# A change to a kernel

A Trainium2 kernel in raw Bass. Each change is traced through the code before it is run; then its result is given, and at the end why.

## The inputs

From the reference program:

~~~python
kernel_name = 'mk_sandwich_d2_jaxref_r4_96a8b0'
~~~

The reference program's inputs, by name, type and shape:

~~~text
L0_attn_x: float32 [2, 2048, 256]
L0_attn_w_attn: float32 [768, 256]
L0_attn_w_proj: float32 [256, 256]
L0_ffn_gate_w: float32 [8, 256]
L0_ffn_w1: float32 [8, 256, 704]
L0_ffn_w2: float32 [8, 704, 256]
L0_ffn_w3: float32 [8, 256, 704]
L0_ffn_sw1: float32 [256, 384]
L0_ffn_sw2: float32 [384, 256]
L0_ffn_sw3: float32 [256, 384]
L1_attn_Wq: float32 [256, 256]
L1_attn_Wk: float32 [256, 256]
L1_attn_Wv: float32 [256, 256]
L1_attn_Wo: float32 [256, 256]
L1_attn_G1: float32 [256, 16]
L1_attn_G2: float32 [16, 256]
L1_attn_gamma: float32 [256]
L1_attn_beta: float32 [256]
L1_attn_theta: float32 [16, 1, 16]
L1_ffn_wf: float32 [256, 256]
L1_ffn_uf: float32 [256, 256]
L1_ffn_bf: float32 [256]
L1_ffn_wi: float32 [256, 256]
L1_ffn_ui: float32 [256, 256]
L1_ffn_bi: float32 [256]
L1_ffn_wc: float32 [256, 256]
L1_ffn_uc: float32 [256, 256]
L1_ffn_bc: float32 [256]
L1_ffn_wo: float32 [256, 256]
L1_ffn_uo: float32 [256, 256]
L1_ffn_bo: float32 [256]
L1_ffn_in_c: float32 [256]
~~~

## The kernel

This version passes the check below. Parts that the changes do not touch are left out, as marked.

~~~python
from contextlib import ExitStack, contextmanager
import numpy as np
import concourse.bass as bass
from concourse import mybir
P = 128
F32 = mybir.dt.float32
F16 = mybir.dt.float16
I32 = mybir.dt.int32
ALU = mybir.AluOpType
ACT = mybir.ActivationFunctionType
AX_X = mybir.AxisListType.X
LANES = (0, 1)
# ... lines 13 to 15 left out
BLOCK = 32
# ... lines 17 to 32 left out
def semaphores(nc, phase, names):
    return {n: nc.alloc_semaphore(f"{phase}_{n}") for n in names.split()}
# ... lines 35 to 77 left out
class Loads:
    def __init__(self, nc, name, pairs):
        self.pairs, self.sem = pairs, nc.alloc_semaphore(name)
    def start(self, e):
        for dst, src in self.pairs:
            e.dma_start(dst, src).then_inc(self.sem, 16)
    def wait(self, e):
        e.wait_ge(self.sem, 16 * len(self.pairs))
def build(nc, A, dram):
    T, C = A["x"].shape
    KC = C // P
    NT = T // P
    E, F = A["w13"].shape[0] // (2 * C), A["w13"].shape[1]
    D = C // HEADS
    KF = -(-F // P)
    SPLIT = P // BLOCK
    BLOCKS = (2 * T + E * (BLOCK - 1)) // BLOCK
    MIXED = -(-E * (SPLIT - 1) // SPLIT)
    PAIRS = -(-(BLOCKS - E * (2 * SPLIT - 1)) // (2 * SPLIT))
    ONES = max(E, -(-(BLOCKS - 2 * SPLIT * PAIRS - MIXED * SPLIT) // SPLIT))
    WHOLE = 2 * PAIRS + ONES
# ... lines 99 to 103 left out
    with ExitStack() as keep:
# ... lines 105 to 108 left out
        K, at = {}, 0
        for n, v in lay.items():
            K[n] = consts[:, at:at + v.shape[1]]
            at += v.shape[1]
        logits, weight = sb("logits", [P, NT, E]), sb("weight", [P, 2, NT])
        place, source = sb("place", [P, 2, NT], I32), sb("source", [P, P // BLOCK, SLOTS], I32)
        expert = sb("expert", [P, PAIRS + ONES + MIXED * SPLIT], I32)
        stage = sb("stage", [P, SPLIT, 3 * C])
# ... lines 117 to 127 left out
        with ExitStack() as moe:
            w13 = moe.enter_context(nc.sbuf_tensor("w13", [P, E, KC, 2 * F], F32))
            assert E * KC == pieces and E * KF % pieces == 0
# ... lines 131 to 143 left out
            def then_experts(w2, xa, lead, hb, yb, mb, V):
                return experts(nc, xn1, yg, w13, lane_w, w2, xa, lead, source, expert, W, stage, tables, K, T, C, KC,
# ... lines 146 to 149 left out
            local_and_route(nc, A, moe, Sw, x1, xn1, xn1T, ysh, logits, weight, place, source, expert, K, T, C, KC, NT, E,
                            PAIRS, ONES, MIXED, first, others, shared, later, w13_piece, w2_piece, then_experts, then_attention)
def local_and_route(nc, A, keep, Sw, x1, xn1, xn1T, ysh, logits, weight, place, source, expert, K, T, C, KC, NT, E, PAIRS,
                    ONES, MIXED, first, others, shared, later, w13_piece, w2_piece, then_experts, then_attention):
    assert T <= 4096
    SPLIT = P // BLOCK
    WHOLE, JOBS = 2 * PAIRS + ONES, PAIRS + ONES
# ... lines 157 to 163 left out
    R = 2 * P
# ... lines 165 to 171 left out
    S = semaphores(nc, "wa", f"xa0 xa1 {outs} xno0 xno1 xts0 xts1 w13 set vb_set mv1 rs1 ap1 xnTp xnT k q v k1 km kmg"
                             " qT vb S mx sub exp pTp pTa pTb pv rec yn yTp yT z st2 mv2 ve2 rs2 ln2 xo mv3 rs3 ap3"
                             " x1p x1T ltp lt lgp lg")
    V = semaphores(nc, "sr", "xt0 xt1 xt2 ha hb hc ga gb gT y yo yst0 yst1 w2"
                             " v e0 e1 x0 x1 pt eq hot token rows mm slot spread src")
    lead = [nc.alloc_semaphore(f"lead{L}") for L in LANES]
    with memory(nc, "wa") as (sb, ps):
        wqkv, wp = sb("wqkv", [P, KC, 3 * C]), sb("wp", [P, KC, C])
        keys = Loads(nc, "l_wk", [(wqkv[:, :, C:2 * C], kcn(A["w_attnT"])[:, :, C:2 * C])])
        own = Loads(nc, "l_wa", [(wqkv[:, :, 0:C], kcn(A["w_attnT"])[:, :, 0:C]),
                                 (wqkv[:, :, 2 * C:3 * C], kcn(A["w_attnT"])[:, :, 2 * C:3 * C]), (wp[:], kcn(A["w_projT"]))])
        XA = [sb(f"xa{r}", [P, C]) for r in range(RX)]
        XO = [sb(f"xo{r}", [P, C]) for r in range(RO)]
        B = [{} for L in LANES]
        X1T = [sb(f"x1T{r}", [P, KC, P]) for r in range(4)]
        LT = sb("lt", [P, P])
        for names in ((("xn1", [P, C]), ("km", [P, KC, HC, P]), ("pr", [P, HEADS, WIN]), ("pT", [P, NB, P])),
                      (("xn", [P, C]), ("xnT", [P, KC, P]), ("qT", [P, KC, P]), ("k1", [P, P]), ("mx", [P, HEADS]),
                       ("rec", [P, HEADS]), ("yn", [P, C]), ("yT", [P, KC, P]), ("zn", [P, C]),
                       ("vb", [P, 2, NB, 2, D + 1]))):
            for L, d in enumerate(B):
                d |= {n: sb(f"{n}{L}", z) for n, z in names}
        for L, d in enumerate(B):
            d["ln1"], d["ln2"], d["ln3"] = Norm(sb, f"lna{L}"), LayerNorm(sb, f"lnb{L}"), Norm(sb, f"lnc{L}")
        bS, bP, bY = ps("S", [P, KC, 512]), ps("P", [P, 2, 512]), ps("Y", [P, 512])
        bxk, bqv, bZ = ps("xk", [P, 512]), ps("qv", [P, 512]), ps("Z", [P, 512])
    w2 = keep.enter_context(nc.sbuf_tensor("w2", [P, E * (A["w2"].shape[0] // E // P), C], F32))
    xa = [keep.enter_context(nc.sbuf_tensor(f"slot_xa{L}", [P, C], F32)) for L in LANES]
    bA, bB, bC, bR, pfx, ptot, psrc = bqv, bxk, bS[:, 0], bS[:, 1], bP[:, 0], bP[:, 1], bY
    pspread = bY[:, P:P + SPLIT * SLOTS].rearrange("p (a n) -> p a n", a=SPLIT)
    with memory(nc, "sr") as (sb, ps):
        sw1, sw3, sw2 = (Sw[n] for n in ("sw1", "sw3", "sw2"))
        XT = [Sw[f"xt{r}"] for r in range(3)]
        GT, YO = ([Sw[f"{n}{L}"] for L in LANES] for n in ("g", "yo"))
        m1, m2, top = sb("m1", [P, NT]), sb("m2", [P, NT]), sb("top", [P, NT])
        eq, ex = sb("eq", [P, NT, E]), sb("ex", [P, NT, E])
        pick = [sb("pick0", [P, NT, E]), sb("pick1", [P, NT, E])]
        rest, rs, dm = sb("rest", [P, NT, E]), sb("rs", [P, NT]), sb("dm", [P, NT])
        mask, inc, pos = sb("mask", [P, E, NT]), sb("inc", [P, E * NT]), sb("pos", [P, E, NT])
        tot = sb("tot", [P, E * NT])
        bi, blk, cum, first_row = sb("bi", [P, E], I32), sb("blk", [P, E]), sb("cum", [P, E]), sb("first", [P, E])
        pair_ends, one_ends = sb("pair_ends", [P, E + 1]), sb("one_ends", [P, E + 1])
        own_rows, rest_blk, rest_cum = sb("own_rows", [P, E]), sb("rest_blk", [P, E]), sb("rest_cum", [P, E])
        jump, end_rows, jump2 = sb("jump", [P, E]), sb("end_rows", [P, E]), sb("jump2", [P, E])
        past, past2 = (b[:].rearrange("p t e -> p (t e)").rearrange("p (e t) -> p e t", e=E) for b in (eq, rest))
        cmp, se = sb("cmp", [P, max(PAIRS, MIXED * SPLIT), E]), sb("se", [P, max(PAIRS, MIXED * SPLIT)])
        pi, row, slot = sb("pi", [P, NT], I32), sb("row", [P, 2, NT]), sb("slot", [P, 2, NT])
        hot = [{"r": sb(f"r_is{L}", [P, Q, P], F16), "s": sb(f"slot_is{L}", [P, Q, SLOTS], F16)} for L in range(3)]
        token, slot_token = sb("token", [P, Q]), sb("slot_token", [P, SLOTS])
        flat = mask[:].rearrange("p e t -> p (e t)")
    ex_tensor, ex_vector, ex_scalar, ex_gpsimd, ex_sync, X = then_experts(
        w2, xa, lead, [bP[:, 0], bP[:, 1], bqv, bxk], [bY, bZ], [bS[:, 0], bS[:, 1]], V)
    keep.close()
    S |= {"first": first.sem, "keys": keys.sem, "own": own.sem, "others": others.sem, "shared": shared.sem}
    cleared = [*S.values(), *V.values()]
    for sem in cleared:
        nc.release_semaphore(sem)
    la_tensor, la_vector, la_scalar, la_gpsimd, la_sync, Z = then_attention(X)
    S3 = bS[:].rearrange("p r (h k) -> p (r h) k", k=WIN)
# ... lines 231 to 236 stand in the diff
    def hot_groups(q):
        n = (q - FIRST_HOT) * 6 - 1
        return tuple(range(max(a, 0), min(a + 3, G)) for a in (n - 3, n)) if 0 <= n + 3 and n - 3 < G else ((), ())
    def row0(g):
        return g // HALF * (T // 2) + g % HALF * R
    def pair_at(b):
        return b // 2 % 2 * 4 + b // 4 * 2 + b % 2
    def by_half(xn):
        return xn[:].rearrange("p (c k) -> p k c", k=KC)
    def load_tokens(e, g):
        if g >= 3:
            e.wait_ge(V["hc"], g - 2)
        for L in LANES:
            e.wait_ge(S[f"xts{L}"], 16 * (row0(g) // R + 1))
        e.dma_start(XT[g % 3][:], kcn(xn1T)[:, :, row0(g):row0(g) + R]).then_inc(V[f"xt{g % 3}"], 16)
    def store_shared(e, g):
        e.wait_ge(V["yo"], g + 1)
        e.dma_start(ysh[row0(g):row0(g) + R, :].rearrange("(q p) c -> p q c", p=P),
                    YO[g % 2][:]).then_inc(V[f"yst{g % 2}"], 16)
    def sync(e):
        for s in range(STEPS):
            for i in tile(s, 0, NT):
                if i >= 2:
                    e.wait_ge(S["ap1"], i - 1)
                if i >= RX:
                    e.wait_ge(S["xo"], i - RX + 1)
                e.dma_start(XA[i % RX][:], rows(A["x"], i)).then_inc(S[f"xa{i % 2}"], 16)
                if i >= 2 and i % 2 == 0 or i == NT - 1:
                    for dst, src in w13_piece((i - 1) // 2):
                        e.dma_start(dst, src).then_inc(S["w13"], 16)
                if i == 3:
                    shared.start(e)
                if i == 5:
                    later.start(e)
            for i in tile(s, 7, NT):
                e.wait_ge(S["ap3"], i + 1)
                e.dma_start(rows(xn1, i), B[i % 2]["xn1"][:]).then_inc(S[f"xno{i % 2}"], 16)
            for i in tile(s, 8, NT):
                e.wait_ge(S["x1T"], i + 1)
                e.dma_start(kcn(xn1T)[:, :, i * P:(i + 1) * P], X1T[i % 4][:]).then_inc(S[f"xts{i % 2}"], 16)
            for i in tile(s, 5, NT):
                e.wait_ge(S["xo"], i + 1)
                e.dma_start(rows(x1, i), XO[i % RO][:]).then_inc(S[f"out{i % RO}"], 16)
            if s == NT:
                for g in range(3):
                    load_tokens(e, g)
            if s == NT + 4:
                load_tokens(e, 3)
        load_tokens(e, 4)
        e.wait_ge(S["w13"], 48 * (NT // 2))
        for r in range(RO):
            e.wait_ge(S[f"out{r}"], 16 * (NT // RO))
        for L in LANES:
            e.wait_ge(S[f"xno{L}"], 16 * (NT // 2))
            e.wait_ge(S[f"xts{L}"], 16 * (NT // 2))
        e.wait_ge(S["lg"], NT // 4)
        for q in range(EARLY, NG + 2):
            for p in range((q - EARLY) * 2, min((q - EARLY + 1) * 2, PIECES)):
# ... lines 295 to 302 left out
        ex_sync(e, 0, JOBS - 2)
        la_sync(e, True)
        ex_sync(e, JOBS - 2, JOBS)
# ... lines 306 to 348 left out
    def spread(e):
        e.wait_ge(V["slot"], 1)
        for a in range(SPLIT):
            for b in range(SPLIT):
# ... lines 353 to 355 left out
    def tensor(e):
        first.wait(e)
        for s in range(STEPS):
# ... lines 359 to 373 left out
            for i in tile(s, 4, NT):
# ... lines 375 to 380 left out
                for b in range(NB):
                    at = pair_at(b)
                    for w in range(2):
                        o = e.matmul(Y[64 * w:64 * w + 64, at * 34:(at + 1) * 34],
                                     d["pT"][:, b, 64 * w:64 * w + 64],
                                     d["vb"][:, w, at].rearrange("p h d -> p (h d)"), start=True, stop=True)
# ... lines 387 to 427 left out
            for i in tile(s, 2, NT):
# ... lines 429 to 439 left out
                else:
                    own.wait(e)
# ... lines 442 to 499 left out
    def vector(e):
# ... lines 501 to 535 left out
        def count():
# ... lines 537 to 543 left out
            cut(blk[:], 2 * SPLIT, PAIRS, pair_ends)
            then(e.tensor_scalar(jump[:], own_rows[:], float(2 * P), None, ALU.mult))
            then(e.tensor_copy(blk[:], rest_blk[:]))
            cut(blk[:], SPLIT, ONES, one_ends)
# ... lines 548 to 578 left out
        def owners():
            for ends_e, at, n in ((pair_ends[:, 1:E + 1], 0, PAIRS), (one_ends[:, 1:E + 1], PAIRS, ONES),
                                  (rest_cum[:], JOBS, MIXED * SPLIT)):
                then(e.tensor_tensor(cmp[:, 0:n], bc(ends_e, 1, n), bc(K["slot"][:, 0:n], 2, E), ALU.is_le))
                then(e.tensor_reduce(se[:, 0:n], cmp[:, 0:n], AX_X, ALU.add))
                then(e.tensor_scalar(expert[:, at:at + n], se[:, 0:n], float(E - 1), None, ALU.min))
# ... lines 585 to 667 left out
        for q in range(EARLY, NG + 1):
# ... lines 669 to 686 left out
            if q == FIRST_HOT + 3:
                e.wait_ge(V["spread"], 1)
                e.tensor_scalar(source[:], pspread, float(SPLIT), K["quarter"], ALU.mult, ALU.add).then_inc(V["src"], 1)
# ... lines 690 to 694 left out
    def scalar(e):
# ... lines 696 to 709 left out
        own.start(e)
# ... lines 711 to 769 left out
            if s == NT + 4:
                shared_rows(0)
            if s == THIRD:
                silu(EARLY)
        for q in range(EARLY, NG + 1):
            for g in tile(q, 0, NG):
                if g > EARLY:
                    silu(g)
            if q == NG:
                e.wait_ge(V["src"], 1)
                e.wait_ge(S["w13"], 48 * (NT // 2))
                e.wait_ge(V["y"], NG - 1)
                ex_scalar(e, "first")
            shared_rows(q - 1)
            if q == FIRST_HOT + 2:
                e.wait_ge(V["x0"], 1)
                e.activation(ex[:], ex[:], ACT.Exp).then_inc(V["e0"], 1)
                e.wait_ge(V["x1"], 1)
                e.activation(dm[:], dm[:], ACT.Exp).then_inc(V["e1"], 1)
        e.wait_ge(V["yo"], NG)
        for L in LANES:
            e.wait_ge(V[f"yst{L}"], 16 * (NG // 2))
        ex_scalar(e, "main")
        la_scalar(e, True)
        ex_scalar(e, "last")
        la_scalar(e, False)
    def gpsimd(e):
        e.memset(B[1]["vb"][:], 0.0).then_inc(S["set"], 1)
        first.wait(e)
        for s in range(STEPS):
            for i in tile(s, 5, NT):
                ln_rstd(e, S, 2, i, B[i % 2]["ln2"], K["half"])
            for i in tile(s, 2, NT):
                d = B[i % 2]
                e.wait_ge(S["k1"], i + 1)
                if i >= 2:
                    e.wait_ge(S["S"], i - 1)
                e.tensor_tensor(d["km"][:, 1], bc(d["k1"][:], 1, HC), bc(K["head_of_16"], 2, P),
                                ALU.mult).then_inc(S["kmg"], 1)
            for i in tile(s, 5, NT):
                e.wait_ge(S["ln2"], i + 1)
                if i >= RO:
                    e.wait_ge(S[f"out{i % RO}"], 16 * (i // RO))
                    e.wait_ge(S["ap3"], i - RO + 1)
                e.tensor_tensor(XO[i % RO][:], B[i % 2]["zn"][:], XA[i % RX][:], ALU.add).then_inc(S["xo"], 1)
            for i in tile(s, 1, NT):
                norm_scale(e, S, "1", i, B[i % 2]["ln1"], K["half"], 3)
            for i in tile(s, 6, NT):
                norm_scale(e, S, "3", i, B[i % 2]["ln3"], K["half"], 3)
        for m in range(G):
            d = hot[m % 3]
            e.wait_ge(V["eq"], m + 1)
            if m >= 2:
                e.wait_ge(V["token"], m // 2)
            e.tensor_tensor(d["s"][:], d["s"][:], bc(token[:], 2, SLOTS), ALU.mult).then_inc(V["hot"], 1)
            if m % 2:
                e.wait_ge(V["hot"], m + 1)
                e.tensor_scalar(token[:], token[:], float(Q * P), None, ALU.add).then_inc(V["token"], 1)
# ... lines 828 to 843 stand in the diff
        block.scalar(scalar)
        block.vector(vector)
        block.gpsimd(gpsimd)
        block.tensor(tensor)
    finish(nc, {f"ex_{n}": v for n, v in X.items()} | {f"la_{n}": v for n, v in Z.items()})
def shared_space(W, space, A, C, KC):
    KF, EW, R, lane = A["sw1"].shape[1] // P, A["gateT"].shape[1], 2 * P, space.shape[1] // 2
    for at, names in ((0, (("gateT", KC, EW), ("xt1", KC, R), ("xt2", KC, R), ("g0", KF, R))),
                      (lane, (("xt0", KC, R), ("g1", KF, R), ("yo0", 2, C), ("yo1", 2, C)))):
        for name, k, n in names:
            W[name] = space[:, at:at + k * n].rearrange("p (k n) -> p k n", k=k)
            at += k * n
        assert at <= 2 * lane
TWO_PI = 2 * np.pi
TURN_HI = 6.28125
TURN_MID = float(np.float32(round((TWO_PI - TURN_HI) * 2 ** 21) / 2 ** 21))
TURN_LO = float(TWO_PI - TURN_HI - TURN_MID)
TO_INT = 1.5 * 2 ** 23
PI_BELOW = float(np.nextafter(np.float32(np.pi), np.float32(0)))
def stage_views(stage, A, names):
    flat, at, views = stage[:].rearrange("p j n -> p (j n)"), 0, {}
    for name, a in names:
        k, n = A[a].shape[0] // P, A[a].shape[1]
        views[name] = chunks(flat[:, at:at + k * n], k)
        at += k * n
    assert at <= flat.shape[1]
    return views
def mixed_space(W, C, KC, KF, F):
    a, b = (W[n][:].rearrange("p k n -> p (k n)") for n in ("wqk", "wvg"))
    return {"g": a[:, 0:F], "yo": a[:, 0:C], "xT": chunks(a[:, F:F + KC * P], KC),
            "gT": chunks(b[:, 0:KF * P], KF), "xa": b[:, KF * P:KF * P + C]}
def experts(nc, xn1, yg, w13, lane_w, w2, xa, lead, source, expert, W, stage, tables, K, T, C, KC, E, PAIRS, ONES, MIXED, F,
            later, wide, hb, yb, mb, V):
    KF = -(-F // P)
    FULL = F // P
    JOBS = PAIRS + ONES
    SLOTS = 2 * PAIRS + ONES
    assert F % P == 64 and KF == UNITS
    S = semaphores(nc, "ex", "xT h si g y yo yst wa wb"
                             " pos ang trnq trn hi mid lo ahead red cs cst"
                             " mpad mxa mxT mst mread mh0 mh1 msi0 msi1 mg0 mg1 mgTp mgTa mgTb my myo myst")
    S |= {f"xa{L}": lead[L] for L in LANES}
    NG = 2 * ((T // 2 - LATE // 2 * P) // (2 * P))
    RING, R = 7, 2 * P
    with memory(nc, "ex") as (sb, _):
        flat = lane_w[:].rearrange("p l k f -> p (l k f)")
        lanes = flat[:, 0:RING * KC * R].rearrange("p (r k n) -> p r k n", r=RING, k=KC)
        at = RING * KC * R
        gT = [sb("gT", [P, KF, R])[:], flat[:, at:at + KF * R].rearrange("p (k n) -> p k n", k=KF)]
        at += KF * R
        xT = [sb("xT", [P, KC, R])[:], flat[:, at:at + KC * R].rearrange("p (k n) -> p k n", k=KC)]
        assert at + KC * R <= flat.shape[1]
        yo = sb("yo", [P, 2, C])
        SPLIT = P // BLOCK
        M = mixed_space(W, C, KC, KF, F)
        TURNS = T // 2 // P
        pos, ang = sb("pos", [P, TURNS]), sb("ang", [P, C])
        trn, red, cs = (sb(n, [P, 2, C]) for n in ("trn", "red", "cs"))
        LEAD = ONES // 2
        ORDER = (*range(PAIRS, PAIRS + LEAD), *range(PAIRS), *range(PAIRS + LEAD, JOBS))
        def is_pair(n):
            return ORDER[n] < PAIRS
        def width(n):
            return R if is_pair(n) else P
        def slots_of(n):
            return (2 * ORDER[n], 2 * ORDER[n] + 1) if is_pair(n) else (PAIRS + ORDER[n],)
        def ticks_of(n):
            first = sum(len(slots_of(j)) for j in range(n))
            return tuple(range(first, first + len(slots_of(n))))
        def turn(h, first):
            return ((h - first) // 3,) if h >= first and (h - first) % 3 == 0 and (h - first) // 3 < TURNS else ()
        HALF0, TAIL, KH = 3 * R, F - FULL * P, KF // 2
        FILLS = (1, 2, 3, 4, 6, 7)
        def mixed(h, part):
            m = (h - 8 - part) // 8
            return (m,) if h >= 8 + part and (h - part) % 8 == 0 and m < MIXED else ()
        def fill_of(h):
            return [(m, n) for n, part in enumerate(FILLS) for m in mixed(h, part)]
        quarters = xn1.rearrange("t (b n) -> (t b) n", n=KC * BLOCK)
        def gather(e, rows_in, slot, done):
            for a in range(SPLIT):
                e.indirect_dma_start(rows_in[:, a * KC * BLOCK:(a + 1) * KC * BLOCK], None, quarters,
                                     bass.IndirectOffsetOnAxis(ap=source[:, a, slot:slot + 1], axis=0)).then_inc(done, 16)
        def lane(n):
            return (0, 1) if is_pair(n) else (n % 2,)
        def uses(q, n):
            return sum(q in lane(j) for j in range(n))
        def last_use(q, n):
            return max([j for j in range(n) if q in lane(j)], default=-1)
        def gpsimd(e, n0, n1):
            for n in range(n0, n1):
                for q, i in zip(lane(n), slots_of(n)):
                    if last_use(q, n) >= 0:
                        e.wait_ge(S["xT"], last_use(q, n) + 1)
                    gather(e, xa[q], i, S[f"xa{q}"])
                for h in ticks_of(n):
                    for m in mixed(h, 0):
                        if m >= 1:
                            e.wait_ge(S["mxT"], m)
                        gather(e, M["xa"], SLOTS + m, S["mxa"])
        def sync(e, n0, n1):
            for n in range(n0, n1):
                i, q = slots_of(n)[0], width(n) // P
                e.wait_ge(S["yo"], n + 1)
                e.dma_start(yg[i * P:(i + q) * P, :].rearrange("(q p) c -> p q c", p=P), yo[:, 0:q]).then_inc(S["yst"], 16)
                for h in ticks_of(n):
                    for m in mixed(h, 5):
                        e.wait_ge(S["myo"], m + 1)
                        e.dma_start(rows(yg, SLOTS + m), M["yo"]).then_inc(S["myst"], 16)
                    if h == SLOTS - 6:
                        e.wait_ge(S["myst"], 16 * MIXED)
                        wide.start(e)
                    for u in turn(h, 5):
                        e.wait_ge(S["cs"], u + 1)
# ... lines 958 to 963 stand in the diff
                return
            if m == AHEAD:
                e.wait_ge(V["yo"], NG)
                for L in LANES:
# ... lines 968 to 974 stand in the diff
        def block(j):
            return slice(BLOCK * j, BLOCK * j + BLOCK)
        def fill(e, h, blocks):
            for m, n in fill_of(h):
                if n % 2:
                    e.wait_ge(S["mread"], 3 * m + n // 2 + 1)
                elif m or n:
                    e.wait_ge(S[("my", "mh0", "mh1")[n // 2]], m + (n > 0))
                for j in blocks:
                    at = JOBS + SPLIT * m + j
                    x = e.value_load(expert[0:1, at:at + 1], min_val=0, max_val=E - 1)
                    if n < 4:
                        c0, c1 = ((0, HALF0), (HALF0, 2 * F))[n // 2]
                        o = e.tensor_copy(stage[:, j:j + 1, 0:c1 - c0], w13[:, bass.ds(x, 1), n % 2, c0:c1])
                    else:
                        o = e.tensor_copy(stage[:, j, 0:KH * C].rearrange("p (k n) -> p k n", k=KH),
                                          w2[:, bass.ds(KF * x + (n - 4) * KH, KH), :])
                if j == SPLIT - 1:
                    o.then_inc(S["mst"], 1)
        def mixed_up(e, k, c0, c1, out):
            for j in range(SPLIT):
                o = e.matmul(out[block(j), 0:c1 - c0], M["xT"][:, k, block(j)], stage[:, j, c0:c1],
                             start=(k == 0), stop=(k == KC - 1))
            return o
        def mixed_products(e, h):
            for m, n in fill_of(h):
                e.wait_ge(S["mst"], len(FILLS) * m + n + 1)
                if n == 0:
                    e.wait_ge(S["mxT"], m + 1)
                    if m >= 1:
                        e.wait_ge(S["myo"], m)
                if n == 2:
                    e.wait_ge(S["mg0"], m + 1)
                if n < 4:
                    mixed_up(e, n % 2, 0, 2 * R, mb[0])
                    o = mixed_up(e, n % 2, 2 * R, HALF0 if n < 2 else 2 * F - HALF0, mb[1])
                else:
                    if n == 4:
                        e.wait_ge(S["mgTa"], m + 1)
                        e.wait_ge(S["mgTb"], m + 1)
                    for k in range(KH):
                        c = (n - 4) * KH + k
                        for j in range(SPLIT):
                            o = e.matmul(mb[0][block(j), 0:C], M["gT"][:, c, block(j)], stage[:, j, k * C:(k + 1) * C],
                                         start=(c == 0), stop=(c == KF - 1))
                o.then_inc(S[("mread", "mh0", "mread", "mh1", "mread", "my")[n]], 1)
            for m in mixed(h, 5):
                e.wait_ge(S["mg1"], m + 1)
                for c in range(FULL):
                    e.transpose(mb[c // 4][:, c % 4 * P:(c % 4 + 1) * P], M["g"][:, c * P:(c + 1) * P], K["ident"])
                e.transpose(mb[1][0:64, P:2 * P], M["g"][:, FULL * P:F], K["ident"]).then_inc(S["mgTp"], 1)
        def mixed_copies(e, h):
            four = mb[0].rearrange("p (c x n) -> p c x n", x=2, n=P)
            for m in mixed(h, 2):
                e.wait_ge(S["mh0"], m + 1)
                if m >= 1:
                    e.wait_ge(S["myst"], 16 * m)
                e.activation(chunks(M["g"][:, 0:2 * P], 2), four[:, :, 0], ACT.Silu)
                e.activation(M["g"][:, 2 * P:3 * P], mb[1][:, 0:P], ACT.Silu).then_inc(S["msi0"], 1)
            for m in mixed(h, 4):
# ... lines 1035 to 1037 left out
            for m in mixed(h, 5):
                e.wait_ge(S["mgTp"], m + 1)
                e.copy(M["gT"][:, 0:4], chunks(mb[0], 4)).then_inc(S["mgTa"], 1)
            for m in mixed(h, 7):
                e.wait_ge(S["my"], m + 1)
                e.copy(M["yo"], mb[0][:, 0:C]).then_inc(S["myo"], 1)
        def mixed_gates(e, h):
            four = mb[0].rearrange("p (c x n) -> p c x n", x=2, n=P)
            for m in mixed(h, 2):
# ... lines 1047 to 1050 left out
            for m in mixed(h, 4):
# ... lines 1052 to 1055 left out
            for m in mixed(h, 5):
# ... lines 1057 to 1065 left out
        def rows_turned(e, n):
            for q in lane(n):
                e.wait_ge(S[f"xa{q}"], 16 * SPLIT * uses(q, n + 1))
# ... lines 1069 to 1073 left out
        def mixed_turned(e, h):
            for m in mixed(h, 0):
                e.wait_ge(S["mxa"], 16 * SPLIT * (m + 1))
# ... lines 1077 to 1092 left out
        def product(e, n):
            y = e.value_load(expert[0:1, ORDER[n]:ORDER[n] + 1], min_val=0, max_val=E - 1)
# ... lines 1095 to 1102 left out
        def tensor(e, part):
            if part == "last":
                product(e, JOBS - 1)
            for n in range(JOBS if part == "main" else 0):
                for u in range(UNITS):
# ... lines 1108 to 1112 left out
                    if u == UNITS - 1 and is_pair(n):
# ... lines 1114 to 1137 left out
        def scalar(e, part):
# ... lines 1139 to 1143 left out
            if part == "last":
                result_copied(e, JOBS - 1)
                return
            e.wait_ge(S["pos"], 1)
            for n in range(JOBS):
                w = width(n)
                for u in range(UNITS):
                    m = UNITS * n + u
                    src = hb[m % len(hb)]
                    e.wait_ge(S["h"], m + 1)
                    if u == 0 and n >= 2:
                        e.wait_ge(S["y"], n - 1)
                    if u < FULL:
                        e.activation(gT[n % 2][:, u, 0:w], src[:, 0:w], ACT.Silu).then_inc(S["si"], 1)
                    else:
                        e.activation(gT[n % 2][64:P, u, 0:w], src[0:64, 0:w], ACT.Silu).then_inc(S["si"], 1)
                    fetch(e, m + AHEAD, 0, "wa")
                    if u == 1:
                        for h in ticks_of(n):
                            tables_on_scalar(e, h)
                    if u == 1 and n >= 1:
                        result_copied(e, n - 1)
                    if u == 2:
                        mixed_copies(e, ticks_of(n)[0])
                    if u == UNITS - 1 and is_pair(n):
                        mixed_copies(e, ticks_of(n)[1])
        def less(e, part, src, done):
            e.scalar_tensor_tensor(red[:], trn[:], -part, src, ALU.mult, ALU.add).then_inc(S[done], 1)
        def tables_on_vector(e, h):
            for u in turn(h, 4):
                e.wait_ge(S["trnq"], u + 1)
                e.tensor_scalar(trn[:], trn[:], TO_INT, TO_INT, ALU.add, ALU.subtract).then_inc(S["trn"], 1)
                e.wait_ge(S["trn"], u + 1)
                if u >= 1:
                    e.wait_ge(S["cs"], u)
                less(e, TURN_HI, bc(ang[:], 1, 2), "hi")
            for u in turn(h, 5):
                e.wait_ge(S["hi"], u + 1)
                less(e, TURN_MID, red[:], "mid")
                e.wait_ge(S["mid"], u + 1)
                less(e, TURN_LO, red[:], "lo")
            for u in turn(h, 6):
                e.wait_ge(S["lo"], u + 1)
                e.tensor_scalar(red[:, 0], red[:, 0], float(np.pi / 2), None, ALU.add).then_inc(S["ahead"], 1)
                e.wait_ge(S["ahead"], u + 1)
                e.tensor_scalar(red[:], red[:], PI_BELOW, -PI_BELOW, ALU.min, ALU.max).then_inc(S["red"], 1)
        def vector(e):
            e.tensor_scalar(pos[:], K["token"][:, 0:TURNS], float(T // 2), None, ALU.add).then_inc(S["pos"], 1)
            for m in range(AHEAD):
                fetch(e, m, 1, "wb")
                if m == 1:
                    rows_turned(e, 0)
            for n in range(JOBS):
                w, g = width(n), gT[n % 2]
                for u in range(UNITS):
                    m = UNITS * n + u
                    src = hb[m % len(hb)]
                    e.wait_ge(S["si"], m + 1)
                    if u < FULL:
                        e.tensor_tensor(g[:, u, 0:w], g[:, u, 0:w], src[:, w:2 * w], ALU.mult).then_inc(S["g"], 1)
                    else:
                        e.tensor_tensor(g[0:64, u, 0:w], g[64:P, u, 0:w], src[64:P, 0:w], ALU.mult).then_inc(S["g"], 1)
                    fetch(e, m + AHEAD, 1, "wb")
                    h = ticks_of(n)
                    if u == 1:
# ... lines 1209 to 1220 stand in the diff
        return tensor, vector, scalar, gpsimd, sync, S
def attention_weights(sb, A, C, KC):
    W = {n: sb(f"la_{n}", s) for n, s in (
        ("wqk", [P, KC, 2 * C]), ("wvg", [P, KC, 2 * C]), ("g2", [P, C]),
        ("gamma", [P, C]), ("beta", [P, C]), ("theta", [P, C]))}
    return W, ([(W["g2"][:], A["G2"])]
               + [(W[n][:], A[n].partition_broadcast(P)) for n in ("gamma", "beta", "theta")]), [
        (W["wqk"][:], kcn(A["Wqk"])), (W["wvg"][:, :, 0:C], kcn(A["Wv"]))]
def recurrence_weights(sb, A, C, KC):
    names = ("wf", "wi", "wc", "wo", "uf", "ui", "uc", "uo")
    W = {n: sb(n, [P, KC, C]) for n in names}
    W |= {"bias": sb("bias", [P, 3, KC]), "c_start": sb("c_start", [P, KC]), "bo": sb("bo_row", [P, C])}
    return W, ([(W[n][:], kcn(A[n])) for n in names]
               + [(W["bias"][:, g, :], A[n]) for g, n in enumerate(("bf", "bi", "bc"))]
               + [(W["c_start"][:], A["in_c"]), (W["bo"][:], A["bo"].partition_broadcast(P))])
class Norm:
    def __init__(self, sb, name):
        self.st, self.mv = sb(f"{name}_st", [P, 6]), sb(f"{name}_mv", [P, 2])
        self.ve, self.rs, self.nm = (sb(f"{name}_{n}", [P, 1]) for n in ("ve", "rs", "nm"))
def norm_stats(e, S, tag, i, ln, src, columns):
    if i >= 2:
        e.wait_ge(S[f"rs{tag}"], columns * (i - 1))
    e.bn_stats(ln.st[:], src).then_inc(S[f"mv{tag}"], 1)
    e.wait_ge(S[f"mv{tag}"], 2 * i + 1)
    e.bn_aggr(ln.mv[:], ln.st[:]).then_inc(S[f"mv{tag}"], 1)
def norm_scale(e, S, tag, i, ln, half, columns):
    n = columns * i
    e.wait_ge(S[f"mv{tag}"], 2 * i + 2)
    e.tensor_scalar(ln.ve[:], ln.mv[:, 1:2], LN_EPS, None, ALU.add).then_inc(S[f"rs{tag}"], 1)
    e.wait_ge(S[f"rs{tag}"], n + 1)
    if i >= 2:
        e.wait_ge(S[f"ap{tag}"], i - 1)
    e.tensor_tensor(ln.rs[:], ln.ve[:], half, ALU.pow).then_inc(S[f"rs{tag}"], 1)
    if columns == 3:
        e.wait_ge(S[f"rs{tag}"], n + 2)
        e.tensor_scalar(ln.nm[:], ln.mv[:, 0:1], ln.rs[:, 0:1], -1.0, ALU.mult, ALU.mult).then_inc(S[f"rs{tag}"], 1)
def norm_apply(e, S, tag, i, ln, src, dst):
    e.wait_ge(S[f"rs{tag}"], 3 * i + 3)
    e.activation(dst, src, ACT.Identity, scale=ln.rs[:, 0:1], bias=ln.nm[:, 0:1]).then_inc(S[f"ap{tag}"], 1)
def attention_recurrence(nc, A, W, Sw, xn1T, x1, ysh, yg, weight, place, tables, K, T, C, KC, ROOM, JOBS, UNITS, MIXED, later, wide, X):
    CH = 4
    HD = C // HEADS
    HALF = T // 2
    NT = T // P
    PAIRS = NT // 2
    G = ("f", "i", "c")
    ident = K["ident"]
    out = A["out"]
    dma = " ".join(f"{n}{L}" for n in ("xa", "ys", "cs", "out") for L in LANES)
    dma += " " + " ".join(f"a{k}{r}" for k in range(2) for r in range(4))
    ln = " ".join(f"{n}{t}" for n in ("mv", "rs", "ap") for t in ("0", "x", "1", "2", "3", "h"))
    S = semaphores(nc, "la", f"{dma} {ln} zero hg hTp hT gp uc0 b0 bias y0 y1 x2 xnTp xnT qkp qks vgp v th gt qr kr"
                             " tq tk qT kT en em0 em1 em2 em3 O oT U st z y ga xo wTp wT gfi nfi fi gc nc ig fc cc uo"
                             " ucb o hb h ho hc hl fx0 fx1 fx2 fx3 fst0 fst1 fh1 fh3 fs fg fy fo")
    with memory(nc, "la") as (sb, ps):
        early = []
        def first(name, shape):
            early.append(int(np.prod(shape[1:])))
# ... lines 1279 to 1293 left out
        assert sum(early) <= ROOM
# ... lines 1295 to 1315 left out
        def at(i):
            return i // 2 * P + i % 2 * HALF
        def rows2(dr, i):
            return dr[at(i):at(i) + P, :]
# ... lines 1320 to 1326 left out
        def matrices_read(e):
            e.wait_ge(X["wa"], UNITS * JOBS)
            e.wait_ge(X["wb"], UNITS * JOBS)
            e.wait_ge(X["mst"], 6 * MIXED)
        def experts_end(e):
            e.wait_ge(X["y"], JOBS)
            e.wait_ge(X["cst"], 16 * (HALF // P))
            e.wait_ge(X["yst"], 16 * JOBS)
            e.wait_ge(X["myst"], 16 * MIXED)
        def late_rows(e, j):
            if j >= 4:
                e.wait_ge(S["fh3"], j - 3)
            r0 = at(NT - LATE + j)
# ... lines 1340 to 1486 left out
        def late_units(e, j):
# ... lines 1488 to 1490 left out
            for w_up, bank, done in zip((sw1, sw3), late_banks(j), ("fh1", "fh3")):
# ... lines 1492 to 1495 left out
                o.then_inc(S[done], 1)
        def tensor(e, ahead):
# ... lines 1498 to 1503 left out
            e.wait_ge(X["yo"], JOBS)
# ... lines 1505 to 1955 left out
                    if i >= 5:
                        e.wait_ge(S["wTp"], i - 4)
                    if i >= 2:
                        e.wait_ge(S["vgp"], i - 1)
                    e.copy(B[i % 2]["xnT"][:], chunks(bX[:, 0:C], KC)).then_inc(S["xnT"], 1)
                for i in tile(s, 8, NT):
                    e.wait_ge(S["wTp"], i + 1)
                    e.wait_ge(S["xnTp"], min(i + 6, NT))
                    if i >= 4:
                        e.wait_ge(S["gc"], i - 3)
                        e.wait_ge(S["o"], i // 2 - 1)
                    e.copy(WT[i % 4][:], chunks(bX[:, C:2 * C], KC)).then_inc(S["wT"], 1)
                if not KEYS_FIRST[0] <= s < KEYS_FIRST[1]:
                    turned(e, s)
                for t in tile(s, 9, NT):
                    if t % 2:
                        gate_functions(e, t)
        def gather(e, i):
            t = i // 2 + i % 2 * PAIRS
            if i >= 4:
                e.wait_ge(S["y1"], i - 3)
            for k in range(2):
                e.indirect_dma_start(YG[k][i % 4][:], None, yg, bass.IndirectOffsetOnAxis(
                    ap=place[:, k, t:t + 1], axis=0)).then_inc(S[f"a{k}{i % 4}"], 16)
        def last_sum(e, i):
            e.wait_ge(S["ap2"], i + 1)
            if i >= 8:
                e.wait_ge(S["ap3"], i - 7)
                e.wait_ge(S["ho"], i // 2 - 3)
            e.tensor_tensor(XO[i % 8][:], B[i % 2]["zn"][:], X2[i % 8][:], ALU.add).then_inc(S["xo"], 1)
        def result(e, u):
            p = H[u % 2]
            e.wait_ge(S["aph"], u + 1)
            for q in range(2):
                o = e.tensor_tensor(p["h"][:, q], p["h"][:, q], XO[(2 * u + q) % 8][:], ALU.add)
            o.then_inc(S["ho"], 1)
        def gpsimd(e):
            half = K["half"]
            matrices_read(e)
            for n in ("state", "v", "hg"):
                e.memset(B[1][n][:], 0.0).then_inc(S["zero"], 1)
            experts_end(e)
            for i in range(2):
                gather(e, i)
            for s in range(STEPS):
                for i in tile(s, 7, NT):
                    if s >= DRAIN:
                        last_sum(e, i)
                for i in tile(s, 6, NT):
                    norm_scale(e, S, "1", i, B[i % 2]["ln1"], half, 2)
                for i in tile(s, 2, NT):
                    d = B[i % 2]
                    e.wait_ge(S["ap0"], i + 1)
                    e.wait_ge(S[f"xa{i % 2}"], 16 * (i // 2 + 1))
                    if i >= 8:
                        e.wait_ge(S["xo"], i - 7)
                        e.wait_ge(S["apx"], i - 7)
                    e.tensor_tensor(X2[i % 8][:], d["zm"][:], d["xa"][:], ALU.add).then_inc(S["x2"], 1)
# ... lines 2014 to 2019 stand in the diff
                    if s >= 4:
                        gather(e, i)
                for u in pair(s, 13):
                    if s < DRAIN:
                        result(e, u)
                for i in tile(s, 1, NT):
                    norm_scale(e, S, "0", i, B[i % 2]["ln0"], half, 3)
                for i in tile(s, 7, NT):
                    if s >= DRAIN:
                        norm_scale(e, S, "3", i, B[i % 2]["ln3"], half, 3)
                for i in tile(s, 6, NT):
                    norm_scale(e, S, "2", i, B[i % 2]["ln2"], half, 3)
                for i in tile(s, 2, NT):
                    norm_scale(e, S, "x", i, B[i % 2]["lnx"], half, 3)
                for i in tile(s, 7, NT):
                    if s < DRAIN:
                        norm_scale(e, S, "3", i, B[i % 2]["ln3"], half, 3)
                for i in tile(s, -2, NT):
                    if s < 4:
                        gather(e, i)
                for u in pair(s, 12):
                    p = H[u % 2]
                    e.wait_ge(S["mvh"], 2 * u + 2)
                    e.tensor_scalar(p["hve"][:], p["hmv"][:, :, 1], LN_EPS, None, ALU.add).then_inc(S["rsh"], 1)
                    e.wait_ge(S["rsh"], 2 * min(u, ON_ACT) + 2 * u + 1)
                    if u >= 2:
                        e.wait_ge(S["aph"], u - 1)
                    e.tensor_tensor(p["hrs"][:], p["hve"][:], half.broadcast_to([P, 2]), ALU.pow).then_inc(S["rsh"], 1)
                    if u < ON_ACT:
                        e.wait_ge(S["rsh"], 4 * u + 2)
                        for q in range(2):
                            e.tensor_scalar(p["hnm"][:, q:q + 1], p["hmv"][:, q, 0:1], p["hrs"][:, q:q + 1], -1.0, ALU.mult,
                                            ALU.mult).then_inc(S["rsh"], 1)
                for u in pair(s, 13):
                    if s >= DRAIN and u < PAIRS - 1:
                        result(e, u)
        S |= {"later": later.sem, "wide": wide.sem, "gates": gates.sem}
        return tensor, vector, scalar, gpsimd, sync, S
def inputs(given):
    def g(name):
        return np.asarray(given[name])
    def t(name):
        return np.ascontiguousarray(g(name).T)
    def padded(a, shape):
        out = np.zeros(shape, a.dtype)
        out[:a.shape[0], :a.shape[1]] = a
        return out
    ffn, att, rec = "L0_ffn_", "L1_attn_", "L1_ffn_"
    d = {"x": np.ascontiguousarray(g("L0_attn_x").reshape(-1, 256)), "w_attnT": t("L0_attn_w_attn"),
         "w_projT": t("L0_attn_w_proj"), "gateT": padded(t(ffn + "gate_w"), (256, 96)),
         "G1": padded(g(att + "G1"), (256, P)), "G2": padded(g(att + "G2"), (P, 256))}
    d |= {n: g(ffn + n) for n in ("sw1", "sw2", "sw3")}
    d["w13"] = np.stack([g(ffn + "w1"), g(ffn + "w3")], 1).reshape(-1, g(ffn + "w1").shape[-1])
    d["w2"] = np.concatenate([padded(a, (-(-a.shape[0] // P) * P, 256)) for a in g(ffn + "w2")])
    d |= {n: g(att + n) for n in ("Wv", "Wo", "gamma", "beta")}
    d |= {"Wqk": np.concatenate([g(att + "Wq"), g(att + "Wk")], 1), "theta": g(att + "theta").reshape(-1)}
    d |= {n: t(rec + n) for n in ("wf", "wi", "wc", "wo", "uf", "ui", "uc", "uo")}
    d |= {n: np.ascontiguousarray(g(rec + n).reshape(-1, P).T) for n in ("bf", "bi", "bc", "in_c")}
# ... lines 2078 to 2080 left out
def kernel(**given):
# ... lines 2082 to 2085 left out
    for name, a in inputs(given).items():
        arrays[f"in_{name}"] = a
        A[name] = nc.dram_tensor(f"in_{name}", a.shape, mybir.dt.from_np(a.dtype), kind="ExternalInput").ap()
    shape = given["L0_attn_x"].shape
    A["out"] = nc.dram_tensor("out", [shape[0] * shape[1], shape[2]], F32, kind="ExternalOutput").ap()
# ... lines 2091 to 2095 left out
~~~

## The check

Each version is built for the chip and then run in the instruction-level simulator with its race detector on. The run must end, and the outputs must be finite and agree with the reference within bounds. A version can fail by a data race, a semaphore race, a deadlock, NaN or inf, wrong values, a read of memory that it has not written, or a refusal by the build. The simulator fills memory that was never written with NaN and refuses most reads of bytes that still belong to an earlier tile. The race detector takes semaphore waits and drains, with what follows from them, as order. Queue order serves between TensorE's matmuls and transposes, except in the row-tile case below; on another engine it does not order a compute instruction's write after an earlier compute instruction's read, whatever the distance. It also counts as data races, when nothing orders them, two engines on one PSUM bank and 32-partition quadrant, reads included; two matmuls from different row tiles of one tiling mode into one bank and quadrant; and two Pool instructions in which different Q7 cores both read or both write the same 16 partitions, the cores being counted from each operand's start partition. A wait on an engine's compute instruction covers its earlier compute instructions. Most reads of SBUF or PSUM bytes last written under another tensor's name are refused, padding included.

## Change 1, to the kernel above

~~~diff
--- before.py
+++ after.py
@@ -231,6 +231,7 @@
     Y = bY[:, 0:HEADS * (D + 1)]
     Y3 = Y.rearrange("p (h d) -> p h d", h=HEADS)
     STEPS = NT + 9
+    FIRST_CLEAR, CLEARED = 8, 5
     EARLY = 2
     THIRD = NT + 6
     FIRST_HOT = 5
@@ -828,16 +829,19 @@
         e.wait_ge(V["src"], 1)
         for L in LANES:
             e.wait_ge(S[f"xno{L}"], 16 * (NT // 2))
-        ex_gpsimd(e, 0, 4)
         e.wait_ge(V["token"], G // 2)
+        ex_gpsimd(e, 0, FIRST_CLEAR)
         for n in ("h", "si", "g"):
             e.wait_ge(X[n], 1)
         for n in ("wa", "wb"):
             e.wait_ge(X[n], UNITS)
         e.wait_ge(X["yst"], 16)
-        for sem in cleared:
-            e.sem_clear(sem)
-        ex_gpsimd(e, 4, JOBS)
+        for n in range(FIRST_CLEAR, JOBS):
+            ex_gpsimd(e, n, n + 1)
+            at = (n - FIRST_CLEAR) * CLEARED
+            for sem in cleared[at:at + CLEARED]:
+                e.sem_clear(sem)
+        assert (JOBS - FIRST_CLEAR) * CLEARED >= len(cleared)
         la_gpsimd(e)
     with nc.Block() as block:
         block.sync(sync)
@@ -958,6 +962,7 @@
                         e.dma_start(rows(tables, u), cs[:].rearrange("p x c -> p (x c)")).then_inc(S["cst"], 16)
             if n1 == JOBS:
                 e.wait_ge(S["cst"], 16 * TURNS)
+        own = {}
         def fetch(e, m, k, done):
             n, u = divmod(m, UNITS)
             if n >= JOBS:
@@ -968,7 +973,9 @@
                     e.wait_ge(V[f"yst{L}"], 16 * (NG // 2))
             if m >= RING:
                 e.wait_ge(S["h"], m - RING + 1)
-            x = e.value_load(expert[0:1, ORDER[n]:ORDER[n] + 1], min_val=0, max_val=E - 1)
+            if u == 0:
+                own[done] = e.value_load(expert[0:1, ORDER[n]:ORDER[n] + 1], min_val=0, max_val=E - 1)
+            x = own[done]
             c0, c1 = u * R, min((u + 1) * R, 2 * F)
             dst, src = lanes[:, m % RING, k:k + 1, 0:c1 - c0], w13[:, bass.ds(x, 1), k, c0:c1]
             (e.tensor_copy(dst, src) if k else e.copy(dst, src)).then_inc(S[done], 1)
@@ -1209,12 +1216,15 @@
                         if n + 1 < JOBS:
                             rows_turned(e, n + 1)
                         fill(e, h[0], (2, 3))
+                        if mixed(h[0], 0):
+                            fill(e, h[0] + 1, range(SPLIT))
                         for t in h:
                             mixed_turned(e, t)
                             tables_on_vector(e, t)
                     if u == 2:
                         mixed_gates(e, h[0])
-                        fill(e, h[0] + 1, range(SPLIT) if is_pair(n) else (0, 1))
+                        if not mixed(h[0], 0):
+                            fill(e, h[0] + 1, range(SPLIT) if is_pair(n) else (0, 1))
                     if u == UNITS - 1 and is_pair(n):
                         mixed_gates(e, h[1])
                         fill(e, h[1] + 1, (0, 1))
@@ -2014,6 +2024,8 @@
                 for i in tile(s, 7, NT):
                     if s < DRAIN:
                         last_sum(e, i)
+                if s == NT + 2:
+                    e.drain()
                 for i in tile(s, -2, NT):
                     if s >= 6:
                         e.wait_ge(S["U"], i - 6)
~~~

### Trace

1. The hunks in order.
- `FIRST_CLEAR, CLEARED = 8, 5` are new local constants of `local_and_route`.
- Pool: the `V["token"]` wait moves ahead of the gathers. Jobs 0..7 are gathered before the waits on `X`. The clears of `cleared` are cut into fives, each chunk after one job's gathers.
- `own = {}`, keyed by "wa" or "wb", holds the expert index; `fetch` loads it only at `u == 0`.
- Vector: `fill(e, h[0] + 1, range(SPLIT))` moves from u==2 to u==1 when `mixed(h[0], 0)` is non-empty. It touches `stage`, `mst` and the wait on `my`.
- Recurrence Pool: one `e.drain()` at `s == NT + 2`.

2. Sizes. The transposes put c//4 into two banks and end with a 64-wide tail at `mb[1][0:64, P:2 * P]`, which gives FULL=5, KF=6 and F=704. C=256 gives KC=2. `pieces` is defined in lines left out, but the `w13` wait of 48·(NT//2) fits NT//2 pieces, so E·2=NT/2. E=8, NT=32, T=4096 gives BLOCKS=263, MIXED=6, PAIRS=26, ONES=8, JOBS=34 and SLOTS=60. The last mixed tick is 8+7+40=55, below 60. E=4 would need tick 31 with only 30 slots, so E=8 is the consistent reading.

3. Does the new assert hold? The `S` string has 50 fixed names plus `outs`, which has RO entries (`out{r}`). Five load semaphores make 55+RO. `V` has 28. The total is 83+RO. RO is in omitted lines but is at most NT=32 by `NT // RO`, so the total is at most 115. The limit is (34−8)·5=130. For RO=4 or 8 the total is 87 or 91, so the last clear follows the gathers of job 25 or 26; at RO=32 it would follow job 30. The assert is met and every semaphore is cleared.

4. Can a clear meet an old wait or increment? Before the first clear stand the same waits: `h`, `si`, `g` ≥1, `wa`, `wb` ≥6, `yst` ≥16. Scalar and Vector still use old semaphores in `fetch` at `m == AHEAD` (`V["yo"]`, `V["yst*"]`), issued at unit 0 of job 0. `yst`≥16 needs job 0's `yo`, which Scalar produces at job 1, u==1, after that fetch. It also needs job 0's product and so Vector's `g` of unit 5, later than Vector's fetch at unit 0. Sync stored job 0 after its own old waits. Pool's own increments end with `token`, and `e.wait_ge(V["token"], G // 2)` still precedes all clears, only earlier. The old side keeps its order.

5. Can the recurrence use a reissued semaphore before its clear? This is the main suspicion, since the clears now run much later. `la_sync(e, True)` follows `ex_sync(e, 0, JOBS - 2)`, whose last trip waits `yo`≥32. That needs job 31, hence its rows through `xa{q}`, hence Pool's gather of job 31. Pool issues that gather after clears that end with job 25 or 26, and with job 30 even for the largest RO. `la_scalar` follows `ex_scalar(e, "main")`, which runs `range(JOBS)`; `la_gpsimd` follows the loop itself. The calls on Tensor and Vector are not printed, but their expert work covers all jobs before the tail: "main" runs `range(JOBS)`, and `vector(e)` is one pass. The expert semaphores come from `then_experts`, called before `release_semaphore`, so they are not among the reused ones. `later` and `wide` are not in `cleared`; both are passed in before the release.

6. Do earlier gathers need anything that the removed split supplied? Jobs 4..7 are pairs with ticks 4,5 / 6,7 / 8,9 / 10,11. Job 7 waits for `xT` ≥7, and Pool need do nothing for that but gather earlier jobs. Tick 8 in job 6 now gathers `M["xa"]` before the wait on `yst`. Its lane waits have already demanded `xT`≥6, and `rows_turned(e, 5)` runs at Vector's u==1 of job 4. `M["xa"]` lies in `wvg`, whose real load is in `wide`, started at h==54 after `myst` is complete. The later gathers keep `mxT`≥m. Pool's wait for `X` needs no clear, so no cycle arises.

7. The expert index. On each engine m runs in order: "first" does the prefetch on Scalar, then "main" continues with `m + AHEAD`, and `own` lives in the enclosing function, so it survives. Vector does m=0..AHEAD−1, then `m + AHEAD`. At m=0 the index is loaded for job 0, used to m=5, and loaded again at m=6 for job 1; m=198 loads for job 33. `n >= JOBS` returns before the load. Scalar and Vector have separate keys, so a register of one engine is not used on the other. Can `fill` overwrite it? `fill` makes its own `value_load` values. A value from `value_load` already serves several instructions, as `y` does in `product`. `expert` is not rewritten after `owners`. How long a builder keeps the register is not printed; nothing shown recycles it.

8. The moved fill. `mixed(h, 0)` is non-empty for h=8,16,…,48. The four leading singles take ticks 0..3, so pairs start at even ticks, up to 55, and all six values are `h[0]` of a pair. `range(SPLIT)` is therefore the same block list as before. `fill_of(8m+9)` holds only (m, 0). `fill_of(8m+8)` is empty because no part in `FILLS` is 0 mod 8, so the neighbouring calls of `fill` with `(2, 3)` and, in the previous job, `(0, 1)` write nothing. The `mst` order stays the same, and the u==2 branch is skipped under the same condition.

9. Can the earlier wait `my`≥m hang? For m=1, h[0]=16. `my` 1 belongs to tick 15, the second tick of the previous pair. Scalar's `mixed_copies(e, ticks_of(n)[1])` waits for that very value at u==5 of that previous job, before it emits `si` for the next job. Vector at u==1 has already waited for that job's `si`, so `my` is satisfied on arrival. The last trip, m=5 at h=48, is the same with tick 47. The wait also covers the earlier matmul reads of `stage`, as Tensor signals `my` on the last of them. For m=0 there is no wait in either version; Vector is in job 6, past the `si` of that job, and the earlier users of `stage` belong to work before the experts.

10. Does the fill ahead of `mixed_turned` invert a dependency? `mixed_turned` at h=16 waits for `mxa`, from Pool's gather, which needs `mxT`≥1 from tick 8. Neither depends on the new fill. Tensor's part 0 waits for both `mst` and `mxT`, in whichever order they arrive.

11. The drain waits for Pool's earlier instructions. It carries no semaphore and sits between two tile loops, so it adds order and cannot join a cycle.

12. Weighing. No fault was found in the printed lines. The riskiest new access is a late clear of a semaphore that the recurrence owns. It is closed by `ex_gpsimd(e, n, n + 1)` for the jobs after the last clear, on which the `yo`≥32 wait in `ex_sync(e, 0, JOBS - 2)` depends. What remains open is the register lifetime behind `own` and the unprinted tail calls. The forecast is a pass.

Verdict before the run: it passes the check (chance of passing: 82 in 100).

### Result

The version passed the check. It also gave the right result on a Trainium2 chip.

## Why change 1 passed

A near version failed with a data race:

~~~text
RaceCondition: Single-core race (core 0)
WRITE(ex_cs) without proper synchronization with prior op WRITE(sr_token) which is Pool instruction #350, but this WRITE is only synchronized with Pool instructions through #349.
Prior Instruction I-16882 :  PL TensorScalarPtr wait:S[sr_hot]>=16 out=[dt.float32@sr_token_set:[[4, 128], [1, 4]]] in=[dt.float32@sr_token_set:[[4, 128], [1, 4]], 512] op0=AluOpType.add reverse0=False op1=AluOpType.bypass reverse1=False apply_transpose=False is_tensor_scalar_addr=False is_scalar_tensor_tensor=False is_tensor_tensor_scan=False negate_second_output=False  update:S[sr_token]++1
[cut]
~~~

From that version to this one:

~~~diff
--- before.py
+++ after.py
@@ -830,6 +830,6 @@
         for L in LANES:
             e.wait_ge(S[f"xno{L}"], 16 * (NT // 2))
+        e.wait_ge(V["token"], G // 2)
         ex_gpsimd(e, 0, FIRST_CLEAR)
-        e.wait_ge(V["token"], G // 2)
         for n in ("h", "si", "g"):
             e.wait_ge(X[n], 1)
~~~

The easy place to break is SBUF reuse. `cs` of the experts lies, by the message, on bytes of `token`, which Pool rewrites last with `e.tensor_scalar(token[:], ...)`.

Nothing makes the `cs` writer wait on `V["token"]` directly in the printed lines. The order comes through Pool's gathers. `red` is finished at tick 6, in job 5, just after Vector's `rows_turned(e, n + 1)` has waited for job 6's rows. The `cs` write likely follows from `red`; its line is not printed.

In the kernel before the change `ex_gpsimd(e, 0, 4)` came first, then the token wait, then the gathers of jobs 4 and up, so job 6's gather carried that wait. With `FIRST_CLEAR` = 8, job 6 falls into the first call. The near version left `e.wait_ge(V["token"], G // 2)` behind that call. Its message says the `ex_cs` write is ordered with Pool only through #349, while the token write is #350, waiting for `sr_hot` >= 16.

This version waits before `ex_gpsimd(e, 0, FIRST_CLEAR)`, so every gather is issued after the last token write has completed. The rule that the message and the repair bear out: a gather issued after a Pool instruction does not show that instruction finished; a semaphore wait does.

The trace in hindsight. The forecast was right, but the trace did not close the real risk. Step 4 treats the moved `V["token"]` wait only as a guard for the clears, "only earlier", and step 6 asks what the removed split supplied without meeting the reuse of `token` bytes by `cs`. Step 12 therefore names a late clear as the riskiest access. Steps 3, 5, 8 and 9 soundly close the other risks: the counts 83+RO, 130, 34 jobs and `yo` at 32 hold when recounted. The result settles for this run the register behind `own`, the tail calls on Tensor and Vector, and the drain. Those calls, the earlier users of `stage` in step 9 and the value of RO rested on left-out lines.

To carry over. When DMA issues move ahead of a semaphore wait on the same queue, check which later writers into reused SBUF got their order only through those DMAs' completion, and whether the wait still stands before the DMA they depend on.
